# A change to a kernel

A Trainium2 kernel in raw Bass for eight cores. Each change is traced through the code before it is run; then its result is given, and at the end why.

## The inputs

The reference program's inputs, by name, type and shape, before any split over the cores:

~~~text
L0_attn_x: float32 [4, 4096, 1024]
L0_attn_ln1_w: float32 [1024]
L0_attn_ln1_b: float32 [1024]
L0_attn_qkv_w: float32 [3072, 1024]
L0_attn_qkv_b: float32 [3072]
L0_attn_proj_w: float32 [1024, 1024]
L0_attn_proj_b: float32 [1024]
L0_attn_ln2_w: float32 [1024]
L0_attn_ln2_b: float32 [1024]
L0_attn_fc1_w: float32 [4096, 1024]
L0_attn_fc1_b: float32 [4096]
L0_attn_fc2_w: float32 [1024, 4096]
L0_attn_fc2_b: float32 [1024]
L0_ffn_w1: float32 [8, 1024, 512]
L0_ffn_b1: float32 [8, 512]
L0_ffn_w2: float32 [8, 512, 1024]
L0_ffn_b2: float32 [8, 1024]
L0_ffn_centroids: float32 [8, 1024]
L0_ffn_w_route: float32 [8, 1024]
L0_c: float32 [4, 1024]
L0_wmod: float32 [1024, 6144]
~~~

## The kernel

This version passes the check below. Parts that the changes do not touch are left out, as marked.

~~~python
import numpy as np
import ml_dtypes
import concourse.bass as bass
import concourse.mybir as mybir
from concourse.bass_utils import run_bass_kernel_spmd
F32 = mybir.dt.float32
BF16 = mybir.dt.bfloat16
U32 = mybir.dt.uint32
AF = mybir.ActivationFunctionType
ALU = mybir.AluOpType
AX = mybir.AxisListType
ts = bass.ts
D = 1024
TOK = 128
NT_OWN = 16
NT_EXT = 18
HEADS = 16
WIN = 384
DFF = 4096
NEXP = 8
# ... lines 21 to 23 left out
CAP_A = 512
CAP_B = 192
FAR = 1e6
NT_ALL = NT_OWN + 4
ROWW = D // 2 + 9
# ... lines 29 to 35 left out
        self.base = 0
# ... lines 37 to 39 left out
class Emitter:
    def __init__(self):
        self.streams = {e: [] for e in ENGS}
    def on(self, eng, fn):
        self.streams[eng].append(fn)
    def wait(self, eng, sem, val):
        if val > 0:
            self.on(eng, lambda e, s=sem.h, v=val: e.wait_ge(s, v))
    def op(self, eng, fn, inc=None):
        if inc is None:
            self.on(eng, fn)
        else:
            sem, k = inc
            self.on(eng, lambda e, f=fn, s=sem.h, kk=k: f(e).then_inc(s, kk))
class Arena:
# ... lines 55 to 60 left out
        self.base = 0
        self.top = nbytes
        self.off = 0
    def alloc(self, name, shape, dtype):
        esz = 2 if dtype == BF16 else 4
        elems = int(np.prod(shape[1:]))
        off = (self.off + 31) & ~31
        assert off + elems * esz <= self.top, (
            f"SBUF arena overflow: {name} {elems * esz}B at {off}")
        c0 = off // esz
        self.off = off + elems * esz
        return self.views[dtype][0:shape[0], c0:c0 + elems]
    def again(self, a, dtype):
        esz = 2 if a.dtype == BF16 else 4
        to = 2 if dtype == BF16 else 4
        c0 = a.offset % a.ap[0][0]
        n = a.ap[1][1]
        return self.views[dtype][0:a.ap[0][1], c0 * esz // to:(c0 + n) * esz // to]
def build_program():
# ... lines 80 to 82 left out
    x_ext = din("x_ext", [NT_EXT * TOK, D])
# ... lines 84 to 95 left out
    fc1b_fm_in = din("fc1b_fm_in", [128, 32])
# ... lines 97 to 99 left out
    ln2_fm = din("ln2_fm", [128, 16])
    b1_fm_in = din("b1_fm_in", [128, 32])
    tri_in = din("tri_in", [128, 128], BF16)
    base_in = din("base_in", [128, 16])
    tid_in = din("tid_in", [128, 16])
# ... lines 105 to 113 left out
    s_x1 = scr("s_x1", [NT_OWN, TOK, D])
    s_s2 = scr("s_s2", [NT_OWN, TOK, D])
    s_modrow = scr("s_modrow", [1, 4 * D])
    s_w = scr("s_w", [32, TOK, 4 * D], BF16)
    s_h2 = scr("s_h2", [NT_OWN, TOK, D], BF16)
    s_xs = [scr("s_xsa", [NEXP * CAP_A, ROWW], U32),
            scr("s_xsb", [NEXP * CAP_B + 64, ROWW], U32)]
    y_out = nc.dram_tensor("y", [NT_ALL * TOK, D], F32, kind="ExternalOutput").ap()
    def sb(name, shape, dtype):
        return nc.alloc_sbuf_tensor(name, list(shape), dtype).ap()
    ones_bf = sb("ones_bf", [1, 128], BF16)
    ones32 = sb("ones32", [1, 128], F32)
    ident_bf = sb("ident_bf", [128, 128], BF16)
    ident32 = sb("ident32", [128, 128], F32)
    b2_bf = sb("b2_bf", [NEXP, D], BF16)
# ... lines 129 to 134 stand in the diff
    A = Arena(nc, nc.sbuf_base, nc.sbuf_top)
    pairs_ps = [nc.alloc_psum_tensor(f"pair{i}", [128, 1024], F32)
                for i in range(2)]
    banks = [nc.alloc_psum_tensor(f"bank{i + 4}", [128, 512], F32)
             for i in range(4)]
    def bf(i):
        if i < 4:
            return pairs_ps[i // 2].ap()[:, (i % 2) * 512:(i % 2) * 512 + 512]
        return banks[i - 4].ap()
    def bb(i):
        if i < 4:
            return pairs_ps[i // 2].bitcast(BF16).ap()[
                :, (i % 2) * 1024:(i % 2) * 1024 + 1024]
        return banks[i - 4].bitcast(BF16).ap()
    E = Emitter()
    sem_stack = []
    def _alloc_sem(name):
        cm = nc.semaphore(name)
        h = cm.__enter__()
        sem_stack.append(cm)
        return Sem(h)
    BAR = _alloc_sem("BAR")
# ... lines 157 to 163 left out
    def barrier():
        for eng in ENGS:
            E.op(eng, lambda e: e.drain(), inc=BAR.bump())
        tgt = BAR.n
        for eng in ENGS:
            E.wait(eng, BAR, tgt)
    ES = {e: _alloc_sem(f"ev_{e}") for e in ("tensor", "vector", "scalar",
                                             "gpsimd")}
    had = {}
    def need(eng, *toks):
        for tk in toks:
            if tk is None or had.get((eng, id(tk[0])), 0) >= tk[1]:
                continue
            had[(eng, id(tk[0]))] = tk[1]
            E.wait(eng, tk[0], tk[1])
    def run(eng, fn, *toks):
        need(eng, *toks)
        E.op(eng, fn, inc=ES[eng].bump())
        return (ES[eng], ES[eng].n)
# ... lines 183 to 185 left out
    def move(eng, dst, src, sem, *toks):
        need(eng, *toks)
        E.op(eng, lambda e: e.dma_start(dst, src), inc=sem.bump(16))
        return (sem, sem.n)
    def mms(out, pairs, *toks):
        n = len(pairs)
        for i, (l, r) in enumerate(pairs):
            fn = (lambda e, l=l, r=r, i=i: e.matmul(
                out, l, r, start=(i == 0), stop=(i == n - 1)))
            if i < n - 1:
                quiet("tensor", fn, *(toks if i == 0 else ()))
        return run("tensor", fn, *(toks if n == 1 else ()))
    def transposes(dst, src, n, *toks):
        for c in range(n):
            fn = (lambda e, c=c: e.transpose(
                dst[:, ts(c, 128)], src[:, ts(c, 128)], ident_bf[:, :]))
            if c < n - 1:
                quiet("tensor", fn, *(toks if c == 0 else ()))
        return run("tensor", fn, *(toks if n == 1 else ()))
    def ln_stats(X, st, *toks):
        run("vector", lambda e: e.bn_stats(st[:, 0:6], X[:, 0:512]), *toks)
        t = run("vector", lambda e: e.bn_stats(st[:, 6:12], X[:, 512:1024]))
        return run("vector", lambda e: e.bn_aggr(st[:, 12:14], st[:, 0:12]), t)
    def ln_rstd(st, out, *toks):
        t = run("gpsimd", lambda e: e.tensor_scalar(
            st[:, 15:16], st[:, 13:14], EPS, None, ALU.add), *toks)
        return run("gpsimd", lambda e: e.tensor_tensor(
            out, st[:, 15:16], nhalf[:, :], ALU.pow), t, T_nhalf)
    def v3(a, n):
        return a.rearrange("p (c w) -> p c w", c=n)
# ... lines 216 to 218 left out
    A.off = A.base
    wqkv_bf = A.alloc("wqkv_bf", [128, 8 * 3072], BF16)
    wproj_bf = A.alloc("wproj_bf", [128, 8 * D], BF16)
    off_k = A.off
    kT = A.alloc("kT", [128, 8 * 12 * 128], BF16)
    vR = A.alloc("vR", [128, 8 * D], BF16)
    off_k2 = A.off
    A.off = off_k
    wmod_a = A.alloc("wmod_a", [128, 8 * 2048], BF16)
    A.off = off_k2
# ... lines 229 to 235 left out
    A.off = off_h
# ... lines 237 to 239 left out
    A.off = off_p
# ... lines 241 to 269 left out
    cb3 = v3(cbc, 8)
# ... lines 271 to 277 left out
    T_cast = {}
    def narrow(i, sem):
        q = i % 16 // 2
        if i < 16:
            src = (wfc2_s[:, ts(q, 4), :] if i % 2 else
                   wfc1_s[:, :, ts(q, 512)])
        else:
# ... lines 285 to 291 stand in the diff
    T_c = move("sync", cfm[:, :], c_fm[:, :], dsem["c"])
    T_ln1 = move("sync", lnfm[:, :], ln1_fm[:, :], dsem["ln1"])
    T_qkbin = move("sync", qkb[:, :], qkvb_fm[:, :], dsem["qkb"])
    move("sync", ident_bf[:, :], ident_bf_in[:, :], dsem["id"])
    T_id = move("sync", ident32[:, :], ident32_in[:, :], dsem["id"])
    T_xl, T_a, T_hst, T_hrdy, T_tr = {}, {}, {}, {}, {}
    def load_x(e):
        T_xl[e] = move("sync", xr[e % 3][:, :], x_ext[ts(e, 128), :],
                       dsem[f"x{e % 3}"], T_a.get(e - 3), T_hst.get(e - 3))
    for e_ in range(3):
        load_x(e_)
# ... lines 303 to 308 stand in the diff
    COL = {"Q": 0, "K": 1024, "V": 2048}
    T_w = {}
    for nm in ("K", "V", "Q"):
        T_w[nm] = move("gpsimd", wq3[:, :, COL[nm]:COL[nm] + 1024],
                       wqkv_s[:, :, COL[nm]:COL[nm] + 1024], dsem["w" + nm])
    T_wp = move("gpsimd", wp3, wproj_s, dsem["wP"])
    T_pb = move("gpsimd", projb_bf[0:1, :], projb_row[0:1, :], dsem["pb"])
    T_mk = move("gpsimd", mask_bf[0:1, :], maskrow[0:1, :], dsem["mk"])
    T_b2 = move("gpsimd", b2_bf[:, :], b2_in[:, :], dsem["b2"])
# ... lines 318 to 320 left out
    for k in range(8):
        T_cbc = run("vector", lambda e, k=k: e.tensor_copy(
            cb3[:, k, :], bass.AP(cfm.tensor, cfm.offset + k,
# ... lines 324 to 361 left out
    def ln_parts(e):
# ... lines 363 to 365 left out
        def p1():
            t["st"] = ln_stats(x, sx, T_xl[e])
        def p2():
            t["r"] = ln_rstd(sx, sx[:, 14:15], t["st"])
            t["c"] = run("vector", lambda en: en.scalar_tensor_tensor(
                x[:, :], x[:, :], sx[:, 12:13], rs(1), ALU.subtract, ALU.mult),
                t["st"], T_sc)
        def p3():
            T_hrdy[e] = run("vector", lambda en: en.scalar_tensor_tensor(
                x[:, :], x[:, :], sx[:, 14:15], rs(0), ALU.mult, ALU.add),
                t["c"], t["r"])
        def p4():
            if 1 <= e <= 16:
                T_hst[e] = move("sync", s_h[e - 1, :, :], x[:, :],
                                dsem[f"sh{e % 3}"], T_hrdy[e])
            t["st2"] = ln_stats(x, sh, T_hrdy[e])
            t["r2"] = ln_rstd(sh, sh[:, 14:15], t["st2"])
# ... lines 383 to 389 left out
    FB = (6, 7)
    fcnt = [0]
    fdone = [None, None]
    def ln_unit(e):
        i = fcnt[0] % 2
        fcnt[0] += 1
        T_tr[e] = transposes(bb(FB[i]), abf[e % 2], 8, T_a[e], fdone[i], T_id)
        def evac():
            g = e // 4
            fdone[i] = T_aT[e] = run("scalar", lambda en: en.activation(
                aT3[g % 2][:, :, ts(e % 4, 128)], v3(bb(FB[i]), 8), AF.Copy),
                T_tr[e])
        return evac
    T_aT, T_K, T_Q, T_V = {}, {}, {}, {}
    def qk_unit(g, kind, m):
# ... lines 405 to 413 left out
        tk = mms(bf(FB[i])[:, 0:n],
                 [(wq3[:, k, c:c + 128], aT3[g % 2][:, k, lo * 128:hi * 128])
                  for k in range(8)], fdone[i], T_ws[kind],
                 *[T_aT[t0 + j] for j in range(lo, hi)])
        def evac():
            ring, dst = (8, qT3) if kind == "Q" else (12, kT3)
            p0 = ((t0 + lo) % ring) * 128
            fdone[i] = run("scalar", lambda en: en.activation(
                dst[:, m, p0:p0 + n], bf(FB[i])[:, 0:n], AF.Identity,
                bias=qkb[:, c // 128:c // 128 + 1],
                scale=QSCALE if kind == "Q" else 1.0), tk, T_wb[kind])
            (T_Q if kind == "Q" else T_K)[(g, m)] = fdone[i]
        return evac
    def v_unit(e, n):
# ... lines 428 to 430 left out
        tk = mms(bf(FB[i])[:, :],
                 [(aT3[g % 2][:, k, ts(e % 4, 128)],
                   wq3[:, k, 2048 + n * 512:2048 + n * 512 + 512])
                  for k in range(8)], fdone[i], T_ws["V"], T_aT[e])
        def evac():
            fdone[i] = T_V[(e, n)] = run("scalar", lambda en: en.activation(
                vR3[:, e % 8, ts(n, 512)], bf(FB[i])[:, :], AF.Copy), tk)
# ... lines 438 to 444 left out
    T_S, T_mx, T_ex, T_T, T_cp, T_pv, T_oe, T_ot = {}, {}, {}, {}, {}, {}, {}, {}
    T_h2l, T_x1, T_x1st, T_pj, T_aoT, T_rr = {}, {}, {}, {}, {}, {}
    NP = NT_OWN * 8
    def pr(p):
        return 1 + p // 8, p % 8
    def s_pair(p):
        e, pl = pr(p)
        toks = [T_ex.get(p - 2), T_Q[(e // 4, pl)]]
# ... lines 453 to 503 left out
    def pv_pair(p):
        e, pl = pr(p)
        toks = [T_cp[p]] + [T_V[(e - 1 + j, pl // 4)] for j in range(3)]
# ... lines 507 to 530 left out
    def ao_unit(e):
# ... lines 532 to 534 left out
        def evac():
            fdone[i] = T_aoT[e] = run("scalar", lambda en: en.activation(
                aoT[e % 2][:, :], bb(FB[i])[:, :], AF.Copy),
                T_ot[e], T_pj.get(e - 2))
        return evac
    def proj_unit(e, n):
# ... lines 541 to 543 left out
        tk = mms(bf(FB[i])[:, :],
                 [(aoT[e % 2][:, ts(k, 128)], wp3[:, k, ts(n, 512)])
                  for k in range(8)]
                 + [(ones_bf[0:1, 0:128], c1_bf[0:1, ts(n, 512)])],
                 fdone[i], T_aoT[e], T_wp, T_c1)
        if n == 1:
            T_pj[e] = tk
        def evac():
            fdone[i] = T_x1[t] = run("vector", lambda en: en.tensor_tensor(
                h2[t % 2][:, ts(n, 512)], bf(FB[i])[:, :],
                h2[t % 2][:, ts(n, 512)], ALU.add), tk, T_h2l[t])
            if n == 1:
                T_x1st[t] = move("sync", s_x1[t, :, :], h2[t % 2][:, :],
                                 dsem[f"s1{t % 2}"], T_x1[t])
        return evac
    def load_h(t):
        T_h2l[t] = move("sync", h2[t % 2][:, :], s_h[t, :, :],
                        dsem[f"h{t % 2}"], T_hst[t + 1], T_x1st.get(t - 2))
# ... lines 562 to 570 left out
    for i, u in enumerate(us):
        ev = u()
# ... lines 573 to 587 left out
    tk = run("scalar", lambda e: e.activation(
        cssq[0:8, :], cent[0:8, :], AF.Square, accum_out=css[0:8, 0:1]), T_cen)
    tk = run("gpsimd", lambda e: e.tensor_scalar(
        css[0:8, 1:2], css[0:8, 0:1], 1e-24, None, ALU.max), tk)
    tk = run("gpsimd", lambda e: e.tensor_tensor(
        css[0:8, 0:1], css[0:8, 1:2], nhalf[0:8, :], ALU.pow), tk, T_nhalf)
    tk = run("vector", lambda e: e.tensor_scalar(
        cnorm_bf[0:8, :], cent[0:8, :], css[0:8, 0:1], None, ALU.mult), tk)
# ... lines 596 to 599 left out
    fdone[0] = T_rw = run("vector", lambda e: e.tensor_copy(
        rw3[:, :, 0:8], v3(bb(6)[:, 0:64], 8)), tk2)
    T_mq, T_mld, T_mrow = {}, {}, {}
    wq4 = v3(wmod_q, 8)
    def load_mod(i):
        T_mld[i] = move("gpsimd", wq4, wmod_s[:, :, 2048 + 256 * i:2304 + 256 * i],
                        dsem["wq"], T_mq.get(i - 1))
    def clamp(g, tmp, tok):
        tk = run("vector", lambda e: e.scalar_tensor_tensor(
            tmp, g, -1.0, g, ALU.mult, ALU.max), tok)
        tk = run("vector", lambda e: e.tensor_scalar(
            tmp, tmp, 0.25, None, ALU.max), tk)
        tk = run("vector", lambda e: e.tensor_scalar(
            g, g, 0.0, 2.0, ALU.is_ge, ALU.mult), tk)
        return run("vector", lambda e: e.scalar_tensor_tensor(
            g, g, -1.0, tmp, ALU.add, ALU.mult), tk)
    def mod_unit(i):
# ... lines 617 to 625 left out
        def evac():
            tk = fdone[fi] = run("scalar", lambda e: e.activation(
                g, bf(FB[fi])[0:1, 0:256], AF.Identity,
                bias=1.0 if j == 2 else 0.0), T_mq[i], T_mrow.get(i - 1))
            if j in (0, 3):
                tk = clamp(g, mrow[0:1, 256:512], tk)
            T_mrow[i] = move("sync", s_modrow[0:1, ts(i, 256)], g, dsem["mr"], tk)
# ... lines 633 to 636 left out
    def fill(i):
        if i < 6:
# ... lines 639 to 644 left out
            src = bass.AP(zr.tensor, zr.offset,
                          [[zr.ap[0][0], np_], [0, n], [1, ROWW]])
        else:
            k = i - 6
            x = y_out[(NT_OWN + 2 * k) * 128:(NT_OWN + 2 * k + 2) * 128, :]
            x = x.rearrange("(p n) (a c) -> p (n a) c", n=2, a=2)
            zr = A.again(zrow, F32)
            src = bass.AP(zr.tensor, zr.offset,
                          [[zr.ap[0][0], 128], [0, 4], [1, D // 2]])
        T_zero.append(move("scalar", x, src, dsem["z"], T_z))
        if i == 7:
# ... lines 656 to 666 stand in the diff
    for p in range(0, NP + 6):
        if p in wins:
            g, gn, left = wins[p]
            us = group_units(g)
            queue = us[0:8] + us[8:16] + us[16:]
            first_q = p + 8
            nq = 0
            if gn is not None:
                lnq = [f for e in range(4 * gn, min(4 * gn + 4, NT_EXT))
                       for f in ln_parts(e) + [lambda e=e: ln_unit(e)()]]
            lnleft = left
        if p + 1 < NP:
            s_pair(p + 1)
        if 0 <= p - 1 < NP:
            copy_pair(p - 1)
        if p >= 2 and (p - 2) % 4 == 3 and p - 2 < NP:
            o_evac(p - 2)
        if p + 1 < NP:
            softmax_pair(p + 1)
        if p % 8 == 2 and p // 8 < NT_OWN:
            load_h(p // 8)
        evs = []
        t = (p - 10) // 8
        if 0 <= t < NT_OWN:
            k = (p - 10) % 8
            if k == 0:
                evs.append(ao_unit(t + 1))
            elif k in (1, 2):
# ... lines 695 to 708 stand in the diff
            if queue:
                if len(evs) == 2:
                    for ev in evs:
                        ev()
                    evs = []
                evs.append(queue.pop(0)())
                T_qkvdone = (ES["tensor"], ES["tensor"].n)
        for ev in evs:
            ev()
        nl = -(-len(lnq) // max(1, lnleft)) if lnq else 0
        for _ in range(nl):
            lnq.pop(0)()
        left -= 1
        lnleft -= 1
        if p < NP:
            t_pair(p)
        if 0 <= p - 1 < NP:
            pv_pair(p - 1)
# ... lines 727 to 857 stand in the diff
        T_mu1[mu] = mms(bf(b)[:, 0:256],
                        [(wf1[:, m // 4 * 8 + k, ts(m % 4, 128)], zT3[g % 2][:, k, :])
                         for k in range(8)], T_ge.get(mu - 2),
                        T_zTe[2 * g], T_zTe[2 * g + 1], T_w1s[m // 4])
        T_ge[mu] = run("scalar", lambda e: e.activation(
            tT[mu % 4][:, :], bf(b)[:, 0:256], AF.Gelu,
            bias=fc1b_fm[:, m:m + 1]), T_mu1[mu], T_2.get(mu - 4),
            T_b1s[m // 4])
    def fc2(mu):
        g, m = divmod(mu, 32)
        for lt in range(2):
            for n in range(2):
                b = 4 + 2 * lt + n
                T_2[mu] = run("tensor", lambda e, lt=lt, n=n, b=b: e.matmul(
                    bf(b)[:, :], tT[mu % 4][:, ts(lt, 128)],
# ... lines 873 to 893 left out
    def out_parts(t):
        y, st, hb = x1r[t % 4], sty_[t % 2], h2b[t % 2]
        tk = {}
        def p1():
            tk["a"] = run("vector", lambda e: e.tensor_tensor(
                y[:, :], y[:, :], rs(2), ALU.mult), T_pa[(t, 1)], T_row[2])
        def p2():
            T_s2[t] = run("vector", lambda e: e.tensor_tensor(
                y[:, :], y[:, :], xres[t % 2][:, :], ALU.add), tk["a"],
                T_res[t])
            move("sync", s_s2[t, :, :], y[:, :], msem[f"s{t % 4}"], T_s2[t])
            T_s2st[t] = move("sync", y_out[ts(t, 128), :], y[:, :],
                             msem[f"s{t % 4}"], T_s2[t])
            if t + 2 < NT_OWN:
                load_res(t + 2)
        def p3():
            tk["s"] = ln_stats(y, st, T_s2[t])
            tk["r"] = ln_rstd(st, st[:, 14:15], tk["s"])
        def p4():
            T_u[t] = run("vector", lambda e: e.scalar_tensor_tensor(
                rs(3), y[:, :], st[:, 12:13], rs(0), ALU.subtract, ALU.mult),
                tk["s"], T_row[0])
        def p5():
# ... lines 917 to 920 left out
            T_h2st[t] = move("sync", s_h2[t, :, :], hb[:, :],
                             msem[f"sh{t % 2}"], T_h2[t])
# ... lines 923 to 925 left out
    def route_parts(t):
# ... lines 927 to 930 left out
        ga, tail = garg[t % 2], h2tail[t % 2]
        tk = {}
        def p1():
            T_sq[t] = run("scalar", lambda e: e.activation(
                sqj[:, :], hb[:, :], AF.Square, accum_out=rn[:, 0:1]), T_h2[t],
                T_sq.get(t - 1))
            T_h2t[t] = transposes(bb(0), hb, 8, T_h2[t], bk0[0])
        def p2():
            bk0[0] = T_h2e[t] = run("vector", lambda e: e.tensor_copy(
                h2T[:, :], bb(0)[:, :]), T_h2t[t], T_lg.get(t - 1))
            tk["x"] = run("gpsimd", lambda e: e.tensor_scalar(
                rn[:, 1:2], rn[:, 0:1], 1e-24, None, ALU.max), T_sq[t])
            tk["rn"] = run("gpsimd", lambda e: e.tensor_tensor(
                rn[:, 2:3], rn[:, 1:2], nhalf[:, :], ALU.pow), tk["x"], T_nhalf)
        def p3():
            T_lg[t] = mms(bf(1)[:, 0:16],
                          [(h2T[:, ts(k, 128)], rw_bf[:, ts(k, 16)])
                           for k in range(8)], T_h2e[t], T_posd.get(t - 1),
                          T_rw, T_b1s[7])
        def p4():
# ... lines 951 to 980 left out
        def p6():
# ... lines 982 to 992 left out
            r2 = bass.AP(r.tensor, r.offset, [[r.ap[0][0], 128], [0, 2], [1, 8]])
# ... lines 994 to 999 left out
            T_idx[t] = run("vector", lambda e: e.scalar_tensor_tensor(
                idx_all[:, ts(t, 2)], pick[:, :], -1.0, pick[:, :], ALU.mult,
                ALU.max), tk["s"])
            tk["g1"] = run("vector", lambda e: e.tensor_scalar(
                tail[:, 1:9], ga[:, 0:8], 0.5, 0.5, ALU.mult, ALU.add),
                tk["th"], *T_sc2.get(t - 2, ()))
            tk["g2"] = run("vector", lambda e: e.tensor_copy(
                tail[:, 0:1], tid[:, t:t + 1]), T_ti)
            T_sc2[t] = []
            for j in range(2):
                need("gpsimd", T_idx[t], T_h2[t], tk["g2"])
                sem = msem[f"g{2 * (t % 2) + j}"]
                E.op("gpsimd", lambda e, j=j: e.indirect_dma_start(
                    s_xs[h][:, :], bass.IndirectOffsetOnAxis(
                        ap=idx_all[:, 2 * t + j:2 * t + j + 1], axis=0),
                    h2u[t % 2][:, :], None, bounds_check=bound[h],
# ... lines 1016 to 1029 stand in the diff
        if mu >= 2:
            fc2(mu - 2)
            g, m = divmod(mu - 2, 32)
            if m == 31:
                take_out(g)
                for t in (2 * g, 2 * g + 1):
                    chores += out_parts(t)
                if g + 2 < 8:
                    for t in (2 * g + 4, 2 * g + 5):
                        chores += prep_parts(t)
                for t in (2 * g, 2 * g + 1):
                    chores += route_parts(t)
        if mu % 12 == 6 and mu // 12 < 16:
# ... lines 1043 to 1064 stand in the diff
    sel_bf = A.alloc("sel_bf", [8, 8 * 128], BF16)
    b1fm = A.alloc("b1fm", [128, 32], F32)
    gate = A.alloc("gate", [128, 16], F32)
    place = A.alloc("place", [128, 16], U32)
    nsel = A.alloc("nsel", [128, 32], F32)
    cnt = A.alloc("cnt", [128, 16], F32)
    bad = A.alloc("bad", [128, 4], F32)
    bad_bf = A.alloc("bad_bf", [128, 1], BF16)
    flag = A.alloc("flag", [1, 1], U32)
    w13 = v3(w1_bf, 64)
# ... lines 1075 to 1090 stand in the diff
        for j in range(-(-CAP[h] // 128)):
            TILES.append((i, j, e * CAP[h] + j * 128))
    first = {}
    for n, (i, j, r0) in enumerate(TILES):
        first.setdefault(i, n)
    T_xsl, T_xt, T_xe, T_f1, T_g, T_f2, T_fv, T_add, T_gate, T_place = (
# ... lines 1097 to 1109 stand in the diff
            sel_bf[0:8, ts(e_, 128)],
            bass.AP(c.tensor, c.offset, [[c.ap[0][0], 8], [0, 128]])))
    tk = run("vector", lambda e: e.reduce_sum(nsel[:, :], v3(mk_all, 32),
                                              axis=AX.X))
    T_n = run("vector", lambda e: e.tensor_reduce(
        bad[:, 0:1], nsel[:, :], AX.X, ALU.max), tk)
    for h in range(2):
        tk = run("tensor", lambda e, h=h: e.matmul(
            bf(3)[:, ts(h, 8)], onesq[:, :], macc[h][:, :], start=True,
            stop=True))
    for h in range(2):
        tk2 = run("vector", lambda e, h=h: e.tensor_scalar(
            cnt[:, ts(h, 8)], bf(3)[:, ts(h, 8)], float(CAP[h]) - 1.0, None,
            ALU.subtract), tk)
    T_cnt = tk2
    tk = run("vector", lambda e: e.tensor_reduce(
        bad[:, 1:2], cnt[:, :], AX.X, ALU.max), tk2)
    tk = run("vector", lambda e: e.tensor_reduce(
        bad[:, 2:3], bad[:, 0:2], AX.X, ALU.max), tk, T_n)
    tk = run("vector", lambda e: e.tensor_scalar(
        bad_bf[:, :], bad[:, 2:3], 1.5, None, ALU.is_ge), tk)
    tk = run("tensor", lambda e: e.matmul(
        bf(3)[0:1, 16:17], bad_bf[:, :], onesq[:, 0:1], start=True, stop=True),
        tk)
    T_flag = run("vector", lambda e: e.tensor_copy(flag[0:1, :],
                                                   bf(3)[0:1, 16:17]), tk)
    def turn(n):
        i, j, r0 = TILES[n]
# ... lines 1138 to 1154 left out
        T_f1[(i, m)] = mms(bf(2 + u % 2)[:, 0:w],
                           [(w13[:, ex * 8 + k, ts(m, 128)], xT3[:, k, 0:w])
                            for k in range(8)],
                           T_g.get(u - 2), T_e1[ex], T_flag,
                           *[T_xe[first[i] + j] for j in range(nt)])
# ... lines 1160 to 1163 left out
    def second_mm(n):
        i, j, r0 = TILES[n]
# ... lines 1166 to 1180 left out
        before = [T_add[k] for k in nxt.get(i - 1, ())]
        need("gpsimd", T_fv[n], T_place[n], *before)
        sem = esem[f"yo{n % 5}"]
        E.op("gpsimd", lambda e: e.indirect_dma_start(
            y_out[:, :], bass.IndirectOffsetOnAxis(
                ap=place[0:w, s:s + 1], axis=0),
            yo[n % 5][0:w, :], None, bounds_check=bound[2], oob_is_err=True,
            compute_op=ALU.add), inc=sem.bump(16))
        T_add[n] = (sem, sem.n)
    NI = len(ITEMS)
    nxt = {i: [n for n, x in enumerate(TILES) if x[0] == i] for i in range(NI)}
    for n in nxt[0]:
        turn(n)
    for i in range(NI):
        for m in range(4):
            first_mm(i, m)
        for n in nxt.get(i + 1, ()):
            turn(n)
        for n in nxt[i]:
            second_mm(n)
    for i in range(5):
        need("gpsimd", (esem[f"yo{i}"], esem[f"yo{i}"].n))
    usual = E.streams
    E.streams = {e: [] for e in ENGS}
    barrier()
    A.off = off_e
    hrow = [A.alloc(f"hrow{i}", [128, D], BF16) for i in range(2)]
    hTd = A.alloc("hTd", [128, D], BF16)
    tE = A.alloc("tE", [128, DEXP], F32)
    tEg = A.alloc("tEg", [128, DEXP], BF16)
    tTd = A.alloc("tTd", [128, DEXP], BF16)
    b1r = A.alloc("b1r", [1, NEXP * DEXP], BF16)
# ... lines 1213 to 1218 stand in the diff
    fsem = {n: _alloc_sem(f"f_{n}") for n in ("b1", "h0", "h1", "s", "o")}
    T_fb1 = move("gpsimd", b1r[0:1, :], b1_row[0:1, :], fsem["b1"])
    def over(a):
        return bass.AP(a.tensor, a.offset, [[a.ap[0][0], 128], [a.ap[1][0], 16],
                                            [0, 8]])
    va = vm_all[:, :]
    v0 = bass.AP(va.tensor, va.offset, [[va.ap[0][0], 128], [8, 16]])
    v1 = bass.AP(va.tensor, va.offset + 1, [[va.ap[0][0], 128], [8, 16]])
    l3, x3, m3 = v3(lg_all, 16), v3(gx[0], 16), v3(gx[1], 16)
    tk = run("vector", lambda e: e.tensor_tensor(x3, l3, over(v0), ALU.subtract))
    tk = run("scalar", lambda e: e.activation(gx[0][:, :], gx[0][:, :], AF.Exp),
             tk)
    tk2 = run("vector", lambda e: e.tensor_tensor(m3, l3, over(v1), ALU.is_ge))
    tk = run("vector", lambda e: e.tensor_tensor(
        gx[0][:, :], gx[0][:, :], gx[1][:, :], ALU.mult), tk, tk2)
    tk = run("vector", lambda e: e.reduce_sum(gs[:, 0:16], x3, axis=AX.X), tk)
    tk = run("vector", lambda e: e.reciprocal(gs[:, 16:32], gs[:, 0:16]), tk)
# ... lines 1236 to 1239 left out
        tk = run("tensor", lambda e, t=t: e.transpose(
            bf(0)[0:8, 0:128], gx[0][:, ts(t, 8)], ident32[:, :]), T_gd, prev)
# ... lines 1242 to 1246 left out
    for t in range(NT_OWN):
        tk = move("sync", hrow[t % 2][:, :], s_h2[t, :, :], fsem[f"h{t % 2}"],
                  f_tt.get(t - 2))
# ... lines 1250 to 1279 left out
        for nn in range(2):
            tok_y = run("vector", lambda e, nn=nn: e.tensor_tensor(
                yd[:, ts(nn, 512)], bf(4 + nn)[:, :], rs(0)[:, ts(nn, 512)],
                ALU.mult), f_o[t], f_ost.get(t - 1))
        tk = run("vector", lambda e: e.tensor_tensor(
            yd[:, :], yd[:, :], sd[:, :], ALU.add), tok_y, T_sd)
        f_ost[t] = move("sync", y_out[ts(t, 128), :], yd[:, :], fsem["o"], tk)
    need("sync", f_ost[NT_OWN - 1])
    general = E.streams
    E.streams = usual
    def last_part(eng):
        need(eng, T_flag)
        def fn(e):
            reg = e.alloc_register(f"flag_{eng}")
            e.reg_load(reg, flag[0:1, 0:1])
            with e.If_ne(reg, 0):
                for f in general[eng]:
                    f(e)
        E.on(eng, fn)
# ... lines 1299 to 1301 left out
def _stage_inputs(inputs):
    f32 = np.float32
    def spare(n, cap):
        out = np.zeros((n, 9), f32)
        out[:, 0] = NT_OWN * TOK + np.arange(n) % cap
# ... lines 1307 to 1309 left out
    shared = {
# ... lines 1311 to 1338 left out
        "base_in": np.tile(np.concatenate([
# ... lines 1340 to 1348 left out
    for core in range(8):
# ... lines 1350 to 1379 left out
    for core in range(8):
# ... lines 1381 to 1385 left out
~~~

## The check

Each version is built for the chip and then run in the instruction-level simulator with its race detector on. The run must end, and the outputs must be finite and agree with the reference within bounds. A version can fail by a data race, a semaphore race, a deadlock, NaN or inf, wrong values, a read of memory that it has not written, or a refusal by the build. The simulator fills memory that was never written with NaN and refuses most reads of bytes that still belong to an earlier tile. The race detector takes semaphore waits and drains, with what follows from them, as order. Queue order serves between TensorE's matmuls and transposes, except in the row-tile case below; on another engine it does not order a compute instruction's write after an earlier compute instruction's read, whatever the distance. It also counts as data races, when nothing orders them, two engines on one PSUM bank and 32-partition quadrant, reads included; two matmuls from different row tiles of one tiling mode into one bank and quadrant; and two Pool instructions in which different Q7 cores both read or both write the same 16 partitions, the cores being counted from each operand's start partition. A wait on an engine's compute instruction covers its earlier compute instructions. Most reads of SBUF or PSUM bytes last written under another tensor's name are refused, padding included.

## Change 1, to the kernel above

~~~diff
--- before.py
+++ after.py
@@ -129,6 +129,10 @@
     rw_bf = sb("rw_bf", [128, 128], BF16)
     repl = sb("repl", [128, 4 * D], F32)
     nhalf = sb("nhalf", [128, 1], F32)
+    lnfm2 = sb("lnfm2", [128, 16], F32)
+    lnb2_bf = sb("lnb2_bf", [128, 8], BF16)
+    fc1b_fm = sb("fc1b_fm", [128, 32], F32)
+    stz = [sb(f"stz{i}", [128, 16], F32) for i in range(4)]
     cbc = sb("cbc", [128, 8 * 128], BF16)
     def rs(i):
         return repl[:, i * D:(i + 1) * D]
@@ -285,7 +289,7 @@
             src = w2_s[q] if i % 2 else w1_s[q]
         T_cast[i] = move("gpsimd", v3(s_w[i], 4 if i % 2 else 8), src, sem)
     dsem = {n: _alloc_sem(f"d_{n}") for n in (
-        *[f"c{i}" for i in range(16)], *[f"f1{i}" for i in range(6)],
+        "ln2", "fb", *[f"c{i}" for i in range(16)], *[f"f1{i}" for i in range(6)],
         "c", "ln1", "qkb", "id", "cen", "wm0", "wm1", "wm2", "wm3", "wK", "wV", "wQ",
         "wP", "pb", "mk", "b2", "x0", "x1", "x2", "sh0", "sh1", "sh2", "h0", "h1",
         "s10", "s11", "wq", "mr", "z")}
@@ -303,6 +307,10 @@
     wr_src = bass.AP(wrouteT.tensor, 0, [[8, 128], [1024, 8], [1, 8]])
     move("sync", v3(wr_st, 8), wr_src, dsem["cen"])
     T_cen = move("sync", cent[:, :], cent_in[:, :], dsem["cen"])
+    T_ln2 = move("sync", lnfm2[:, :], ln2_fm[:, :], dsem["ln2"])
+    T_fb = move("sync", fc1b_fm[:, :], fc1b_fm_in[:, :], dsem["fb"])
+    T_lnb2 = run("vector", lambda e: e.tensor_copy(lnb2_bf[:, :], lnfm2[:, 8:16]),
+                 T_ln2)
     T_wm = [move("gpsimd", wm3[:, 2 * i:2 * i + 2, :],
                  wmod_s[:, 2 * i:2 * i + 2, 0:2048], dsem[f"wm{i}"])
             for i in range(4)]
@@ -656,11 +664,130 @@
             for h in range(2):
                 move("scalar", s_xs[h][:, D // 2:ROWW], (spare_a, spare_b)[h][:, :],
                      dsem["z"], T_zero[-1])
+    off_a = A.off
+    A.off = A.base
+    wfc1_bf = A.alloc("wfc1_bf", [128, 8 * DFF], BF16)
+    wfc2_bf = A.alloc("wfc2_bf", [128, 32 * D], BF16)
+    x1r = [A.alloc(f"x1r{i}", [128, D], F32) for i in range(4)]
+    zb = A.alloc("zb", [128, D], BF16)
+    zT = [A.alloc(f"zT{i}", [128, 8 * 256], BF16) for i in range(2)]
+    off_z = A.off
+    lg_all = A.alloc("lg_all", [128, NT_OWN * 8], F32)
+    mk_all = A.alloc("mk_all", [128, NT_OWN * 16], F32)
+    vm_all = A.alloc("vm_all", [128, NT_OWN * 8], F32)
+    idx_all = A.alloc("idx_all", [128, NT_OWN * 2], U32)
+    macc = [A.alloc(f"macc{i}", [128, 8], BF16) for i in range(2)]
+    base_c = A.alloc("base_c", [128, 16], F32)
+    onesq = A.alloc("onesq", [128, 128], BF16)
+    off_r = A.off
+    xres = [A.alloc(f"xres{i}", [128, D], F32) for i in range(2)]
+    tT = [A.alloc(f"tT{i}", [128, 256], BF16) for i in range(4)]
+    h2u = [A.alloc(f"h2u{i}", [128, ROWW], U32) for i in range(2)]
+    h2b = [A.again(h, BF16)[:, 0:D] for h in h2u]
+    h2tail = [A.again(h, F32)[:, D // 2:ROWW] for h in h2u]
+    h2T = A.alloc("h2T", [128, D], BF16)
+    sqj = A.alloc("sqj", [128, D], BF16)
+    fc2b_bf = A.alloc("fc2b_bf", [1, D], BF16)
+    tri = A.alloc("tri", [128, 128], BF16)
+    sty_ = [A.alloc(f"sty{i}", [128, 16], F32) for i in range(2)]
+    rin = [A.alloc(f"rin{i}", [128, 4], F32) for i in range(2)]
+    mskb = A.alloc("mskb", [128, 8], BF16)
+    rows = A.alloc("rows", [128, 8], F32)
+    past = A.alloc("past", [128, 8], F32)
+    prod = A.alloc("prod", [128, 16], F32)
+    pick = A.alloc("pick", [128, 2], F32)
+    tid = A.alloc("tid", [128, NT_OWN], F32)
+    garg = [A.alloc(f"garg{i}", [128, 16], F32) for i in range(2)]
+    wf1 = v3(wfc1_bf, 64)
+    wf2 = v3(wfc2_bf, 32)
+    zT3 = [v3(z, 8) for z in zT]
+    msem = {n: _alloc_sem(f"m_{n}") for n in (
+        [f"f1{i}" for i in range(8)] + [f"f2{i}" for i in range(8)]
+        + [f"c{i}" for i in range(16, 32)] + ["f2b", "tr", "bc", "ti", "r0", "r1", "r2"]
+        + [f"x{i}" for i in range(4)] + [f"r{i}x" for i in range(2)]
+        + [f"s{i}" for i in range(4)] + ["sh0", "sh1"]
+        + [f"g{i}" for i in range(4)])}
+    CAP = (CAP_A, CAP_B)
+    bound = {}
+    def set_bounds(e):
+        for h in range(2):
+            reg = e.alloc_register(f"bound{h}")
+            e.reg_mov(reg, NEXP * CAP[h] - 1)
+            bound[h] = e.snap(reg)
+        reg = e.alloc_register("bound2")
+        e.reg_mov(reg, NT_ALL * TOK - 1)
+        bound[2] = e.snap(reg)
+    E.on("gpsimd", set_bounds)
+    def wide(j):
+        return bass.AP(s_modrow.tensor, j * D, [[0, 128], [1, D]])
+    T_m1, T_res, T_s2, T_s2st, T_u, T_h2 = {}, {}, {}, {}, {}, {}
+    T_h2st, T_sc2, T_h2t, T_h2e, T_sq, T_lg = {}, {}, {}, {}, {}, {}
+    T_lgd, T_pos, T_posd, T_msk, T_idx, T_macc = {}, {}, {}, {}, {}, {}
+    def load_x1(t, *toks):
+        T_m1[t] = move("sync", x1r[t % 4][:, :], s_x1[t, :, :],
+                       msem[f"x{t % 4}"], T_s2st.get(t - 4), T_u.get(t - 4),
+                       *toks)
+    def load_res(t):
+        T_res[t] = move("sync", xres[t % 2][:, :], x_ext[ts(t + 1, 128), :],
+                        msem[f"r{t % 2}x"], T_s2.get(t - 2))
+    T_zt, T_zTe, T_zb, T_mu1, T_ge, T_2, T_2o, T_pa = {}, {}, {}, {}, {}, {}, {}, {}
+    T_w1s, T_b1s = {}, {}
+    bk0 = [None]
+    def fold(q, b=1, tok=None):
+        for m in range(4 * q, 4 * q + 4):
+            tk = mms(bf(b)[:, 64 + m:65 + m],
+                     [(wf1[:, 8 * q + k, ts(m % 4, 128)], lnb2_bf[:, k:k + 1])
+                      for k in range(8)], T_f1[q], T_lnb2, T_b1s.get(q - 1), tok)
+        T_b1s[q] = run("vector", lambda e: e.tensor_tensor(
+            fc1b_fm[:, 4 * q:4 * q + 4], bf(b)[:, 64 + 4 * q:68 + 4 * q],
+            fc1b_fm[:, 4 * q:4 * q + 4], ALU.add), tk, T_fb)
+        for k in range(8):
+            T_w1s[q] = run("vector", lambda e, k=k: e.tensor_scalar(
+                wf1[:, 8 * q + k, :], wf1[:, 8 * q + k, :],
+                lnfm2[:, k:k + 1], None, ALU.mult), tk, T_ln2)
+    def prep_parts(t, *toks):
+        x, st, g = x1r[t % 4], stz[t % 4], t // 2
+        tk = {}
+        def p1():
+            tk["s"] = ln_stats(x, st, T_m1[t])
+            tk["r"] = ln_rstd(st, st[:, 14:15], tk["s"])
+        def p2():
+            T_zb[t] = run("vector", lambda en: en.tensor_scalar(
+                zb[:, :], x[:, :], st[:, 12:13], st[:, 14:15],
+                ALU.subtract, ALU.mult), tk["r"], tk["s"], T_zt.get(t - 1),
+                *toks)
+        def p3():
+            T_zt[t] = transposes(bb(0), zb, 8, T_zb[t], bk0[0])
+        def p4():
+            bk0[0] = T_zTe[t] = run("vector", lambda en: en.tensor_copy(
+                zT3[g % 2][:, :, ts(t % 2, 128)], v3(bb(0), 8)),
+                T_zt[t], T_mu1.get((g - 1) * 32 - 1))
+        return [p1, p2, p3, p4]
+    def z_unit(t):
+        i = fcnt[0] % 2
+        fcnt[0] += 1
+        T_zt[t] = transposes(bb(FB[i]), zb, 8, T_zb[t], fdone[i])
+        def evac():
+            fdone[i] = T_zTe[t] = run("vector", lambda e: e.tensor_copy(
+                zT3[0][:, :, ts(t % 2, 128)], v3(bb(FB[i]), 8)), T_zt[t])
+        return evac
+    def fold_unit(q):
+        i = fcnt[0] % 2
+        fcnt[0] += 1
+        fold(q, FB[i], fdone[i])
+        fdone[i] = T_b1s[q]
+        return lambda: None
+    T_f1, T_f2 = {}, {}
+    A.off = off_a
+    zp = []
+    tail = {117: lambda: zp[0][0](), 118: lambda: zp[0][1](), 119: lambda: z_unit(0),
+            120: lambda: zp[1][0](), 121: lambda: zp[1][1](), 122: lambda: z_unit(1)}
+    for q in range(4):
+        tail[123 + 2 * q] = lambda q=q: fold_unit(q)
     s_pair(0)
     softmax_pair(0)
     queue = []
     lnq = []
-    T_f1 = {}
     wins = {0: (1, 2, 14), 16: (2, 3, 30), 48: (3, 4, 30), 80: (4, None, 30)}
     left = 1
     first_q = 0
@@ -695,14 +822,27 @@
                 evs.append(proj_unit(t + 1, k - 1))
         if p % 8 == 4 and p < NP:
             evs.append(mod_unit(p // 8))
-        if p % 5 == 3 and p // 5 < 16:
-            narrow(p // 5, dsem[f"c{p // 5}"])
-        if p == 113:
-            assert not queue
-            for q in range(6):
-                T_f1[q] = move("scalar", wqkv_bf[:, ts(q, 4096)], s_w[2 * q],
-                               dsem[f"f1{q}"], T_cast[2 * q], T_qkvdone)
-        if p % 8 == 6 and p // 8 < 8:
+        if p % 8 == 6 and p // 8 < 16:
+            narrow(p // 8, dsem[f"c{p // 8}"])
+        if 113 <= p < 119:
+            assert not queue and not lnq
+            q = p - 113
+            T_f1[q] = move("sync", wqkv_bf[:, ts(q, 4096)], s_w[2 * q],
+                           dsem[f"f1{q}"], T_cast[2 * q], T_qkvdone)
+        if p == 114:
+            for t in range(4):
+                load_x1(t, T_qkvdone, T_a[15], T_a[16], T_a[17], T_hst[15],
+                        T_hst[16], T_tr[16], T_tr[17])
+            zp = [prep_parts(t, T_tr[16], T_tr[17]) for t in range(2)]
+        if p in tail:
+            ev = tail[p]()
+            if ev is not None:
+                evs.append(ev)
+        if p == 128:
+            for q in range(3):
+                T_f2[q] = move("sync", kT[:, ts(q, 4096)], s_w[2 * q + 1],
+                               msem[f"f2{q}"], T_cast[2 * q + 1], T_S[NP - 1])
+        if p % 8 == 2 and p // 8 < 8:
             fill(p // 8)
         nu = -(-len(queue) // max(1, left))
         for _ in range(min(nu, 2)):
@@ -727,131 +867,26 @@
     for n in ("s10", "s11", "sh0", "sh1", "sh2", "mr", "z"):
         need("sync", (dsem[n], dsem[n].n))
     barrier()
-    A.off = A.base
-    wfc1_bf = A.alloc("wfc1_bf", [128, 8 * DFF], BF16)
-    wfc2_bf = A.alloc("wfc2_bf", [128, 32 * D], BF16)
-    lg_all = A.alloc("lg_all", [128, NT_OWN * 8], F32)
-    mk_all = A.alloc("mk_all", [128, NT_OWN * 16], F32)
-    vm_all = A.alloc("vm_all", [128, NT_OWN * 8], F32)
-    idx_all = A.alloc("idx_all", [128, NT_OWN * 2], U32)
-    macc = [A.alloc(f"macc{i}", [128, 8], BF16) for i in range(2)]
-    base_c = A.alloc("base_c", [128, 16], F32)
-    onesq = A.alloc("onesq", [128, 128], BF16)
-    off_r = A.off
-    x1r = [A.alloc(f"x1r{i}", [128, D], F32) for i in range(4)]
-    xres = [A.alloc(f"xres{i}", [128, D], F32) for i in range(2)]
-    zb = A.alloc("zb", [128, D], BF16)
-    zT = [A.alloc(f"zT{i}", [128, 8 * 256], BF16) for i in range(2)]
-    tT = [A.alloc(f"tT{i}", [128, 256], BF16) for i in range(4)]
-    h2u = [A.alloc(f"h2u{i}", [128, ROWW], U32) for i in range(2)]
-    h2b = [A.again(h, BF16)[:, 0:D] for h in h2u]
-    h2tail = [A.again(h, F32)[:, D // 2:ROWW] for h in h2u]
-    h2T = A.alloc("h2T", [128, D], BF16)
-    sqj = A.alloc("sqj", [128, D], BF16)
-    fc1b_fm = A.alloc("fc1b_fm", [128, 32], F32)
-    fc2b_bf = A.alloc("fc2b_bf", [1, D], BF16)
-    lnfm2 = A.alloc("lnfm2", [128, 16], F32)
-    lnb2_bf = A.alloc("lnb2_bf", [128, 8], BF16)
-    tri = A.alloc("tri", [128, 128], BF16)
-    stz = [A.alloc(f"stz{i}", [128, 16], F32) for i in range(4)]
-    sty_ = [A.alloc(f"sty{i}", [128, 16], F32) for i in range(2)]
-    rin = [A.alloc(f"rin{i}", [128, 4], F32) for i in range(2)]
-    mskb = A.alloc("mskb", [128, 8], BF16)
-    rows = A.alloc("rows", [128, 8], F32)
-    past = A.alloc("past", [128, 8], F32)
-    prod = A.alloc("prod", [128, 16], F32)
-    pick = A.alloc("pick", [128, 2], F32)
-    tid = A.alloc("tid", [128, NT_OWN], F32)
-    garg = [A.alloc(f"garg{i}", [128, 16], F32) for i in range(2)]
-    wf1 = v3(wfc1_bf, 64)
-    wf2 = v3(wfc2_bf, 32)
-    zT3 = [v3(z, 8) for z in zT]
-    msem = {n: _alloc_sem(f"m_{n}") for n in (
-        [f"f1{i}" for i in range(8)] + [f"f2{i}" for i in range(8)]
-        + [f"c{i}" for i in range(16, 32)] + ["fb", "f2b", "ln", "tr", "bc", "ti", "r0", "r1", "r2"]
-        + [f"x{i}" for i in range(4)] + [f"r{i}x" for i in range(2)]
-        + [f"s{i}" for i in range(4)] + ["sh0", "sh1"]
-        + [f"g{i}" for i in range(4)])}
-    CAP = (CAP_A, CAP_B)
-    bound = {}
-    def set_bounds(e):
-        for h in range(2):
-            reg = e.alloc_register(f"bound{h}")
-            e.reg_mov(reg, NEXP * CAP[h] - 1)
-            bound[h] = e.snap(reg)
-        reg = e.alloc_register("bound2")
-        e.reg_mov(reg, NT_ALL * TOK - 1)
-        bound[2] = e.snap(reg)
-    E.on("gpsimd", set_bounds)
-    def wide(j):
-        return bass.AP(s_modrow.tensor, j * D, [[0, 128], [1, D]])
-    T_m1, T_res, T_s2, T_s2st, T_u, T_h2 = {}, {}, {}, {}, {}, {}
-    T_h2st, T_sc2, T_h2t, T_h2e, T_sq, T_lg = {}, {}, {}, {}, {}, {}
-    T_lgd, T_pos, T_posd, T_msk, T_idx, T_macc = {}, {}, {}, {}, {}, {}
-    def load_x1(t):
-        T_m1[t] = move("sync", x1r[t % 4][:, :], s_x1[t, :, :],
-                       msem[f"x{t % 4}"], T_s2st.get(t - 4), T_u.get(t - 4))
-    def load_res(t):
-        T_res[t] = move("sync", xres[t % 2][:, :], x_ext[ts(t + 1, 128), :],
-                        msem[f"r{t % 2}x"], T_s2.get(t - 2))
-    load_x1(0)
-    load_x1(1)
-    T_ln2 = move("sync", lnfm2[:, :], ln2_fm[:, :], msem["ln"])
-    T_fb = move("sync", fc1b_fm[:, :], fc1b_fm_in[:, :], msem["fb"])
-    for t in (2, 3):
-        load_x1(t)
-    T_row = [move("sync", rs(i), wide(j), msem[f"r{i}"])
-             for i, j in ((0, 2), (1, 1), (2, 0))]
+    for q in range(8):
+        if q not in T_f2:
+            T_f2[q] = move("sync", wfc2_bf[:, ts(q, 4096)], s_w[2 * q + 1],
+                           msem[f"f2{q}"], T_cast[2 * q + 1])
+        if q == 3:
+            T_row = [move("sync", rs(i), wide(j), msem[f"r{i}"])
+                     for i, j in ((0, 2), (1, 1), (2, 0))]
+            T_tri = move("sync", tri[:, :], tri_in[:, :], msem["tr"])
+            T_ti = move("sync", tid[:, :], tid_in[:, :], msem["ti"])
+            T_bc = move("sync", base_c[:, :], base_in[:, :], msem["bc"])
+        if q in (3, 4):
+            T_f1[q + 3] = move("sync", wfc1_bf[:, ts(q + 3, 4096)],
+                               s_w[2 * q + 6], msem[f"f1{q + 3}"],
+                               T_cast[2 * q + 6])
     for t in (0, 1):
         load_res(t)
-    T_tri = move("sync", tri[:, :], tri_in[:, :], msem["tr"])
-    T_ti = move("sync", tid[:, :], tid_in[:, :], msem["ti"])
-    T_bc = move("sync", base_c[:, :], base_in[:, :], msem["bc"])
-    T_f2 = {}
-    for q in range(8):
-        if q not in T_f1:
-            T_f1[q] = move("scalar", wfc1_bf[:, ts(q, 4096)], s_w[2 * q],
-                           msem[f"f1{q}"], T_cast[2 * q])
-        T_f2[q] = move("scalar", wfc2_bf[:, ts(q, 4096)], s_w[2 * q + 1],
-                       msem[f"f2{q}"], T_cast[2 * q + 1])
     T_f2b = move("gpsimd", fc2b_bf[0:1, :], fc2b_row[0:1, :], msem["f2b"])
     T_onesq = run("vector", lambda e: e.memset(onesq[:, :], 1.0))
     for i in range(2):
         T_macc[i] = run("vector", lambda e, i=i: e.memset(macc[i][:, :], 0.0))
-    T_lnb2 = run("vector", lambda e: e.tensor_copy(lnb2_bf[:, :], lnfm2[:, 8:16]),
-                 T_ln2)
-    T_zt, T_zTe, T_zb, T_mu1, T_ge, T_2, T_2o, T_pa = {}, {}, {}, {}, {}, {}, {}, {}
-    T_w1s, T_b1s = {}, {}
-    bk0 = [None]
-    def fold(q):
-        for m in range(4 * q, 4 * q + 4):
-            tk = mms(bf(1)[:, 64 + m:65 + m],
-                     [(wf1[:, 8 * q + k, ts(m % 4, 128)], lnb2_bf[:, k:k + 1])
-                      for k in range(8)], T_f1[q], T_lnb2, T_b1s.get(q - 1))
-        T_b1s[q] = run("vector", lambda e: e.tensor_tensor(
-            fc1b_fm[:, 4 * q:4 * q + 4], bf(1)[:, 64 + 4 * q:68 + 4 * q],
-            fc1b_fm[:, 4 * q:4 * q + 4], ALU.add), tk, T_fb)
-        for k in range(8):
-            T_w1s[q] = run("vector", lambda e, k=k: e.tensor_scalar(
-                wf1[:, 8 * q + k, :], wf1[:, 8 * q + k, :],
-                lnfm2[:, k:k + 1], None, ALU.mult), tk, T_ln2)
-    def prep_parts(t):
-        x, st, g = x1r[t % 4], stz[t % 4], t // 2
-        tk = {}
-        def p1():
-            tk["s"] = ln_stats(x, st, T_m1[t])
-            tk["r"] = ln_rstd(st, st[:, 14:15], tk["s"])
-        def p2():
-            T_zb[t] = run("vector", lambda en: en.tensor_scalar(
-                zb[:, :], x[:, :], st[:, 12:13], st[:, 14:15],
-                ALU.subtract, ALU.mult), tk["r"], tk["s"], T_zt.get(t - 1))
-        def p3():
-            T_zt[t] = transposes(bb(0), zb, 8, T_zb[t], bk0[0])
-        def p4():
-            bk0[0] = T_zTe[t] = run("vector", lambda en: en.tensor_copy(
-                zT3[g % 2][:, :, ts(t % 2, 128)], v3(bb(0), 8)),
-                T_zt[t], T_mu1.get((g - 1) * 32 - 1))
-        return [p1, p2, p3, p4]
     def fc1(mu):
         g, m = divmod(mu, 32)
         b = 2 + mu % 2
@@ -1016,14 +1051,9 @@
                     oob_is_err=False), inc=sem.bump(16))
                 T_sc2[t].append((sem, sem.n))
         return [p1, p2, p3, p4, p5, p6]
-    for t in range(2):
-        for f in prep_parts(t):
-            f()
     chores = [f for t in (2, 3) for f in prep_parts(t)]
     for mu in range(256 + 2):
-        if mu == 0:
-            fold(0)
-        if mu % 4 == 1 and mu // 4 < 7:
+        if mu % 4 == 1 and mu // 4 < 7 and mu // 4 + 1 not in T_w1s:
             fold(mu // 4 + 1)
         if mu < 256:
             fc1(mu)
@@ -1043,22 +1073,38 @@
             narrow(16 + mu // 12, msem[f"c{16 + mu // 12}"])
         if chores and mu % 32 >= 2:
             chores.pop(0)()
-    for f in chores:
+    esem = {n: _alloc_sem(f"e_{n}") for n in (
+        [f"w1{i}" for i in range(8)] + [f"w2{i}" for i in range(8)]
+        + ["b1", "gb"] + [f"xs{i}" for i in range(8)]
+        + [f"yo{i}" for i in range(5)])}
+    T_e1, T_e2 = {}, {}
+    def load_expert(i):
+        T_e1[i] = move("sync", wfc1_bf[:, ts(i, 4096)], s_w[16 + 2 * i],
+                       esem[f"w1{i}"], T_cast[16 + 2 * i], T_mu1[255])
+        T_e2[i] = move("sync", wfc2_bf[:, ts(i, 4096)], s_w[17 + 2 * i],
+                       esem[f"w2{i}"], T_cast[17 + 2 * i], T_2o[NT_OWN - 1])
+    load_expert(0)
+    load_expert(1)
+    for i, f in enumerate(chores):
+        if i == 10:
+            for e_ in range(2, NEXP):
+                load_expert(e_)
         f()
     for n in ["sh0", "sh1"] + [f"s{i}" for i in range(4)]:
-        need("sync", (msem[n], msem[n].n))
+        need("gpsimd", (msem[n], msem[n].n))
     for n in [f"g{i}" for i in range(4)]:
         need("gpsimd", (msem[n], msem[n].n))
     barrier()
     A.off = A.base
     w1_bf = A.alloc("w1_bf", [128, NEXP * 8 * DEXP], BF16)
     w2_bf = A.alloc("w2_bf", [128, NEXP * 4 * D], BF16)
-    A.off = off_r
     off_e = A.off
     xsu = [A.alloc(f"xs{i}", [128, ROWW], U32) for i in range(8)]
     xs = [A.again(x, BF16)[:, 0:D] for x in xsu]
     xtail = [A.again(x, F32)[:, D // 2:ROWW] for x in xsu]
     xT = A.alloc("xT", [128, 8 * 512], BF16)
+    assert A.off <= off_z
+    A.off = off_r
     hT = A.alloc("hT", [128, 4 * 512], BF16)
     yo = [A.alloc(f"yo{i}", [128, D], F32) for i in range(5)]
     off_f = A.off
@@ -1075,16 +1121,6 @@
     w23 = v3(w2_bf, 32)
     xT3 = v3(xT, 8)
     hT3 = v3(hT, 4)
-    esem = {n: _alloc_sem(f"e_{n}") for n in (
-        [f"w1{i}" for i in range(8)] + [f"w2{i}" for i in range(8)]
-        + ["b1", "gb"] + [f"xs{i}" for i in range(8)]
-        + [f"yo{i}" for i in range(5)])}
-    T_e1, T_e2 = {}, {}
-    for e_ in range(NEXP):
-        T_e1[e_] = move("scalar", w1_bf[:, ts(e_, 4096)], s_w[16 + 2 * e_],
-                        esem[f"w1{e_}"], T_cast[16 + 2 * e_])
-        T_e2[e_] = move("scalar", w2_bf[:, ts(e_, 4096)], s_w[17 + 2 * e_],
-                        esem[f"w2{e_}"], T_cast[17 + 2 * e_])
     ITEMS = [(h, e) for h in range(2) for e in range(NEXP)]
     TILES = []
     for i, (h, e) in enumerate(ITEMS):
@@ -1097,13 +1133,13 @@
         {}, {}, {}, {}, {}, {}, {}, {}, {}, {})
     def load_xs(n):
         i, j, r0 = TILES[n]
-        T_xsl[n] = move("sync", xsu[n % 8][:, :], s_xs[ITEMS[i][0]][r0:r0 + 128, :],
+        T_xsl[n] = move("scalar", xsu[n % 8][:, :], s_xs[ITEMS[i][0]][r0:r0 + 128, :],
                         esem[f"xs{n % 8}"], T_xt.get(n - 8), T_gate.get(n - 8),
                         T_place.get(n - 8))
     for n in range(8):
         load_xs(n)
-    T_b1 = move("sync", b1fm[:, :], b1_fm_in[:, :], esem["b1"])
-    T_gb = move("sync", rs(0), wide(3), esem["gb"])
+    T_b1 = move("gpsimd", b1fm[:, :], b1_fm_in[:, :], esem["b1"])
+    T_gb = move("gpsimd", rs(0), wide(3), esem["gb"])
     for e_ in range(NEXP):
         c = ident_bf[0:8, e_:e_ + 1]
         T_sel = run("vector", lambda e, e_=e_, c=c: e.tensor_copy(
@@ -1213,6 +1249,8 @@
     gx = [A.alloc(f"gx{i}", [128, 8 * NT_OWN], F32) for i in range(2)]
     gs = A.alloc("gs", [128, 2 * NT_OWN], F32)
     gTb = A.alloc("gTb", [8, NT_OWN * TOK], BF16)
+    assert A.off <= off_z
+    A.off = off_r
     yd = A.alloc("yd", [128, D], F32)
     sd = A.alloc("sd", [128, D], F32)
     assert A.off <= off_f
~~~

### Trace

1. Hunks in order.
- Names: lnfm2, lnb2_bf, fc1b_fm and stz leave the arena for fixed SBUF.
- Semaphores: dsem gains "ln2" and "fb"; msem loses "fb" and "ln".
- Early part: loads of lnfm2 and fc1b_fm, and the cast to lnb2_bf.
- Phase-2 allocations and helpers move ahead of the attention loop, with x1r, zb, zT placed directly behind wfc2_bf. New `z_unit`, `fold_unit`, `tail`.
- Loop: narrow at p%8==6, fill at p%8==2, f1 loads on sync at p=113..118, load_x1 at 114, kT overwritten at 128.
- After the barrier: remaining f2/f1 loads on sync; fold(0) and the inline preps go.
- Phase-2 end: experts load before the barrier; store waits move to gpsimd.
- Phase 3: xs and xT at off_e, hT and yo at off_r, xs loads on scalar, b1fm and rs(0) loads on gpsimd. General path: yd and sd at off_r.

2. Can the new order deadlock? Every `need` takes a token already emitted, and each stream runs in emission order. The moved calls keep this: at p=113 T_cast[0] exists (narrow(0) at p=6), at p=118 T_cast[10] exists (p=86), at p=128 T_cast[5] exists (p=46), and after the loop T_cast[15] exists (p=126). No cycle can form.

3. Fixed operands. lnfm2 is filled under T_ln2 before `T_lnb2` reads columns 8:16, and the scaling in fold waits T_ln2. fc1b_fm is added to under T_fb. All four names are written before their first reads, under those names.

4. Layout in arena bytes. Old: wqkv 49152, wproj to 65536, kT to 90112, vR to 106496. New: wfc1 0..65536, wfc2 to 131072, x1r to 147456, zb to 149504, zT to 157696 (off_z). `wqkv_bf[:, ts(q, 4096)]` for q=0..5 ends at 49152, exactly wqkv; kT for q=0..2 ends at 90112, exactly kT. Both match the wfc1/wfc2 offsets.

5. Are wqkv readers done at p=113? `assert not queue and not lnq` and T_qkvdone, set at each queue pop, cover every QKV matmul. Proj reads wproj, which is not touched until T_f1[6] and T_f1[7] after the barrier. kT: s_pair(127) is emitted at p=126, and the load at 128 waits `T_S[NP - 1]`; tensor's earlier reads are covered. V keeps its bytes until the barrier.

6. What lies under x1r, zb, zT in phase 1? Lines 229 to 239 are left out. The tokens name xr (T_a and T_hst for e=15, 16, all three slots with T_a[17]), abf (T_tr) and, by T_qkvdone, aT. zb's writes follow T_m1, and zT's follow zb through T_zt, so they inherit all of these. Any other buffer there cannot be judged from the page.

7. load_x1 at p=114 reads s_x1[0..3], formerly behind a barrier; its own tokens name no T_x1st. Is the DRAM read ordered after the stores? In the same iteration, earlier, load_h(14) runs on sync and waits `T_x1st.get(t - 2)`, T_x1st[12] on s10, set at p=108. At p=106 load_h(13) waited T_x1st[11] on s11. Full counts on these cover t=0,2 and t=1,3. Stores sharing a semaphore were separated by those same waits, so counts are unambiguous. The read is ordered.

8. PSUM rotation over banks 6 and 7: a third unit in one iteration, taken before the pending evacuations in `evs` are emitted, would read a stale fdone. p=119: z_unit alone. p=122 (k=0): ao_unit and z_unit(1), two. p=123: proj and fold_unit(0), two. p=124: proj and mod_unit, no tail. p=125, 127, 129: fold only. The queue is empty, so never three. `fold_unit` sets fdone[i]=T_b1s[q] at once, the only PSUM reader of that bank; the scaling afterwards touches SBUF.
z_unit(1) reads zb written under `T_zt.get(t - 1)`=T_zt[0]. Tail lambdas returning None are skipped, and ident_bf was already waited for by tensor in ln_unit.

9. fold. For q=0 four groups of 8 matmuls write columns 64..67, each starting and finishing before the next, so clearing the bank's bits harms no open sum. The in-place scale waits tk, the last matmul that reads the quarter, which itself followed T_f1. Quarters 4 to 7 fold at mu=13, 17, 21, 25 on bank 1; fc1 first needs quarter 4 at mu=16. T_f1[6] and T_f1[7] are issued at q=3 and 4. At mu=1, 5, 9 the `not in T_w1s` test skips.

10. After the barrier T_row, T_tri, T_ti, T_bc are defined, because q=3 always passes. fc1(0) finds T_zTe[0] and T_zTe[1] from the tail. Prep of t=2 waits T_zt[1] before rewriting zb, and uses bank 0 behind the barrier.

11. Early experts. T_mu1[255] covers wfc1 readers; `T_2o[NT_OWN - 1]` stands for fc2's last reads, but the lines setting T_2o are left out. T_cast reaches 31 at mu=186. At i==10, are there enough chores? At mu=257 g=7 adds at least 10 out parts and 12 route parts, and 257%32=1 pops none, so experts 2 to 7 are loaded. The remaining chores read neither weight buffer.

12. Store waits on gpsimd: its drain comes after them, and every engine waits BAR, so scalar's xs loads, overwriting x1r as DMA source, and the later y_out adds are ordered. The general path's reads of s_s2 and s_h2 inherit it. gpsimd writing rs(0) and b1fm is a plain F32 DMA, behind the barrier.

13. Space. Phase 3 low part: eight xs at pitch 2112 from 131072 end at 147940; xT from 147968 to 156160, below off_z 157696. off_r: 157696+512+1024+512+128, macc to 159920, base_c 159936..160000, onesq to 160256. hT to 164352, yo to 184832, sel_bf to 186880, then b1fm, gate, place, nsel, cnt to 187328, bad to 187344, bad_bf at 187360, flag at 187392 ends 187396. Fixed tensors: 1536+2048+256+16384+4+464+2048=22740, about 22784 padded. Phase 3's total is about 210180 against about 208 KiB usable per the Trainium skill's SBUF page. Phase 3 fits by about 2.8 KB.
General path: hrow to 135168, hTd, tE, tEg, tTd to 141312, b1r to 149504, gx, gs, gTb to 154752, below off_z; yd and sd end at 168448, below off_f. lg_all and vm_all survive.

14. Late binding: the tail lambdas read `zp`, rebound at p=114 before their first use at p=117; loop variables t and q rebound at p=113..118 and 128 are not used later in the iteration. Moving set_bounds earlier keeps it before the first indirect DMA. Fill at p%8==2 still waits T_z.

15. Weighing: no printed line leaves an access unordered or unwritten. The riskiest new access is the s_x1 read at p=114, closed by load_h's `T_x1st.get(t - 2)` on the same sync stream. Residual risk sits in the hidden layout under x1r, zb, zT and the T_2o key. The forecast is that the version passes.

Verdict before the run: it passes the check (chance of passing: 77 in 100).

### Result

The version failed with a data race.

~~~text
RaceCondition: Single-core race (core 0)
WRITE(arena_43) without proper synchronization with prior op READ(arena_43) which is SP_sequencer instruction #399, but this WRITE is only synchronized with SP_sequencer instructions through #397.
Prior Instruction I-437 :  SP TensorLoad out=[R[SP_flag_sync]] in=[dt.uint32@arena_43_set+46848:[[47512, 1], [1, 1]]] 
Current Instruction I-16036 : DVE TensorCopy out=[dt.uint32@arena_43_set+46848:[[47512, 1], [1, 1]]] in=[dt.float32@pair1_set+528:[[1024, 1], [1, 1]]]  update:S[ev_vector]++1
~~~

## Trying a fix

The earlier READ is SP's `reg_load` of the flag; the WRITE is DVE's `T_flag` copy. Offset 46848 times 4 is 187392, `flag`, and source 528 is `bf(3)` column 16. The write is ordered only after SP #397, the read is #399, so SP loads the flag without waiting. `last_part` calls `need(eng, T_flag)` after the general streams are recorded. There sync waits for later ev_vector counts, as in `f_ost[t]`, and `had` keeps them although `E.streams = usual` follows. The wait is dropped. Before the change, `load_xs` on sync likely gave the usual stream a later vector wait through `T_gate`; moving it to scalar removed that. The repair tried here puts the wait in the usual stream before recording, for every engine. Restoring `had` instead could expose unprinted later waits to counts only the general arm produces.

~~~diff
--- before.py
+++ after.py
@@ -1237,4 +1237,6 @@
     for i in range(5):
         need("gpsimd", (esem[f"yo{i}"], esem[f"yo{i}"].n))
+    for eng in ENGS:
+        need(eng, T_flag)
     usual = E.streams
     E.streams = {e: [] for e in ENGS}
~~~

Sync's `had` for ev_vector is still below `T_flag` at the new place, so an unconditional wait enters its usual stream ahead of `reg_load`. Engines that have already waited that far emit nothing. The flag copy depends on nothing that sync still has to do, so no deadlock arises, and no space or count changes. The remaining risk is a fault that the race hid late in phase 3 or in the unprinted final lines. Chance of passing: 88 in 100.

The patched version passed the check.

The run confirms that an unconditional wait on `T_flag`, ahead of `reg_load`, removes the reported race; the patched version was not run on a chip. It cures the fault. In the usual streams nothing printed stands between the new place and `last_part`, so no overlap and no part of the change is given up. `had` stays raised after the swap; saving and restoring it there is another place to mend. The try's worry about unprinted later waits is a guess.

## Why change 1 failed

The deciding rule is in the printed code: `need` drops a wait by the record `had`, which is shared by the usual and the conditional streams. Before the change, the later `load_xs` calls on sync likely covered the register load with waits of their own; those calls and the definitions of their tokens are not printed. The Trainium skill's overview says engines synchronize only through semaphores, so a chip is exposed too: SP could branch on a stale flag while others do not, and a `barrier()` in the general path would never be met (not run).

The trace in hindsight. Step 12 stopped short. It followed the moved `load_xs`, `T_b1` and `T_gb` to their new engines, but never asked what sync lost with them. No step visited `last_part`, where an engine reads `flag`. Step 2's remark that every `need` takes an emitted token holds and serves for deadlock, but the trace never checked that a call to `need` yields a wait in the stream that executes. Listing sync's remaining phase 3 instructions, as printed, would have left only the register load and the branch behind it. The patched version adds the missing wait to that list.

Step 15's claim that no printed line leaves an access unordered was therefore false.

Step 13 put `flag` at the byte that the message gives. The arena holds 47512 times 4, or 190048 bytes, so 2652 bytes remain above 187396, slightly less than the 2.8 KB stated.

To carry over. When a change moves DMAs off an engine, list which waits that engine loses and check that each later access on it that relied on them is still ordered in the stream that executes. Where a builder drops waits by a record of earlier ones, check that waits emitted into a conditional stream are not counted for the stream outside it.
